# A change to a kernel

A Trainium2 kernel in raw Bass. Each change is traced through the code before it is run; then its result is given, and at the end why.

## The inputs

From the reference program:

~~~python
kernel_name = 'mk_adaln_ffn_d1_seqx_r8_26a2a9'
~~~

The reference program's inputs, by name, type and shape:

~~~text
x: float32 [32, 32, 256]
itok_B_0_7: int32 [32]
L0_cond_Wg: float32 [256, 1024]
L0_cond_Wu: float32 [256, 1024]
L0_cond_Wd: float32 [1024, 256]
L0_cond_Ag: float32 [8, 256, 16]
L0_cond_Bg: float32 [8, 16, 1024]
L0_cond_Au: float32 [8, 256, 16]
L0_cond_Bu: float32 [8, 16, 1024]
L0_cond_Ad: float32 [8, 1024, 16]
L0_cond_Bd: float32 [8, 16, 256]
L0_ffn_ln_w: float32 [256]
L0_ffn_ff_ln_w: float32 [256]
L0_ffn_wq: float32 [256, 2048]
L0_ffn_wk: float32 [256, 512]
L0_ffn_wv: float32 [256, 512]
L0_ffn_wo: float32 [2048, 256]
L0_ffn_wg: float32 [256, 16]
L0_ffn_w1: float32 [16, 256, 256]
L0_ffn_w3: float32 [16, 256, 256]
L0_ffn_w2: float32 [16, 256, 256]
~~~

## The kernel

This version passes the check below. Parts that the changes do not touch are left out, as marked.

~~~python
from contextlib import ExitStack
import numpy as np
import concourse.bass as bass
from concourse import mybir
ALU = mybir.AluOpType
ACT = mybir.ActivationFunctionType
F32 = mybir.dt.float32
F32R = mybir.dt.float32r
BF16 = mybir.dt.bfloat16
I32 = mybir.dt.int32
U32 = mybir.dt.uint32
AX = mybir.AxisListType
P = 128
SEQ = 32
D = 256
KD = D // P
T = 1024
NT = T // P
SPT = P // SEQ
GROUP = 512
NG = T // GROUP
TPG = GROUP // P
X_STEP, XA_STEP, ROWS_STEP = 2, 4, 12
# ... lines 24 to 29 stand in the diff
QPK = HEADS // KVH
KVP = KVH // 2
HALF = KVH * SPT // 2
QKC = (HEADS + KVH) * HD // GROUP
NE, TOPK = 16, 4
EPS = 1e-5
SCALE = 1.0 / 8.0
WG, WU, BG, BU, WD, AD, MCOLS = 0, 256, 512, 640, 768, 1024, 1152
AG, AU, BD, HCOLS = 0, 256, 512, 768
QCHUNKS = (HEADS + 2 * KVH) * HD // GROUP
OCHUNKS = 4
OPARTS = KVP * QPK // 2
ECOLS = 3 * KD * D
ROW, WT, TOKEN = 276, 256, 272
CAP = T // P
SLOTS = NE * T
TRASH = T
ORDER = (0, 1, 2, 3, 4, 5, 13, 14, 15, 6, 7, 8, 9, 10, 11, 12)
NDYN = (T * TOPK + NE * (P - 1)) // P - NE
NBLK = NE + NDYN
HXR, XSR, YR, NACC = 4, 8, 6, 3
ROWS_DVE = NT - 2
TOP, INDEX, FLOATS, HIT, SEL, LESS, COUNT = 1, 2, 3, 4, 5, 6, 7
W13, W13_LO, WCOLS, W2COLS = 0, KD * 2 * D, KD * 4 * D, KD * D
R_THR, R_TRI, R_BLK, R_OFF = 0, 112, 368, 399
RCOLS = 430
C_COS, C_SIN, C_MASK, C_LN, C_FF, C_EXP, C_EPS, CCOLS = 0, 64, 128, 384, 386, 388, 389, 390
def build(nc, x, seq_adapter, cond_head, cond_w, qkv_w, wo_w, gate_w, expert_w, norms, consts, ff_row, route_tab, out):
    with ExitStack() as ctx:
        cursor = [nc.sbuf_base + 31 & ~31]
        def sb(name, shape, dt=F32):
            size = mybir.dt.size(dt) * int(np.prod(shape[1:]))
            t = nc.alloc_sbuf_tensor_at(name, shape, dt, offset=cursor[0])
            cursor[0] += size + 31 & ~31
            assert cursor[0] <= nc.sbuf_usable_end, (name, cursor[0], nc.sbuf_usable_end)
            return t
        def pair(name, shape):
            return sb(name + "_hi", shape, F32R), sb(name + "_lo", shape, F32R)
        def sem(name):
            return ctx.enter_context(nc.semaphore(name))
        def ps(name, shape):
            return ctx.enter_context(nc.psum_tensor(name, shape, F32))
        resid = sb("resid", [P, NT, D])
        ident = sb("ident", [P, P])
        cst = sb("cst", [P, CCOLS])
        staging_at = cursor[0]
        staging = sb("staging", [P, 2, MCOLS])
        seq_ids = sb("seq_ids", [P, NT * SPT], I32)
        part_id = sb("part_id", [P, 1], I32)
# ... lines 79 to 88 left out
        eidx = sb("eidx", [P, NE], I32)
# ... lines 90 to 107 left out
        fill = sb("fill", [P, ROW])
# ... lines 109 to 146 left out
        after = cursor[0]
# ... lines 148 to 155 left out
        ew_raw = [nc.alloc_sbuf_tensor_at(f"ew_raw{e}", [P, W13_LO], F32, offset=qkv_at + 4 * (e * WCOLS + W13_LO)) for e in range(NE)]
        acc_rows = [nc.alloc_sbuf_tensor_at(f"acc_rows{i}", [P, NT, D], F32, offset=qkv_at + 4 * i * NT * D) for i in range(NACC)]
        cursor[0] = qkv_at + 4 * NE * WCOLS
        msilu = sb("msilu", [P, D])
        mact = sb("mact", [P, 2, D])
        mactT = sb("mactT", [P, KD * P])
        cursor[0] = probs_end
        ew2 = sb("ew2", [P, NE, W2COLS])
        xs = nc.alloc_sbuf_tensor_at("xs", [P, XSR, ROW], F32, offset=staging_at)
        assert XSR * ROW <= 2 * MCOLS
        last_oT = [nc.alloc_sbuf_tensor_at(f"last_oT{i}", [P, QPK, P], F32R, offset=cursor[0] - 4 * W2COLS * (NE - 10) + 4 * QPK * P * i)
                   for i in range(2)]
        y = sb("y", [P, YR, D])
        xsT_hi, xsT_lo = pair("xsT", [P, 2, KD * P])
        parts_at = cursor[0]
        tab = sb("tab", [1, RCOLS])
        ends = sb("ends", [1, NE])
        full = sb("full", [1, NE, CAP - 1])
        more = sb("more", [1, NE])
        earlier = sb("earlier", [1, NE, NE])
        end_blk = sb("end_blk", [1, NE])
        step_row = sb("step_row", [1, NE])
        over = sb("over", [1, NDYN, NE])
        passed = sb("passed", [1, NDYN, NE])
        owner = sb("owner", [1, NDYN])
        row_sum = sb("row_sum", [1, NDYN])
        table_end = cursor[0]
        cursor[0] = parts_at
        w2_hi, w2_lo = pair("w2", [P, 2, W2COLS])
        assert cursor[0] >= table_end
        mactT_hi, mactT_lo = pair("mactT", [P, 2, KD * P])
        blk_rows = sb("blk_rows", [1, NDYN], I32)
        blk_exp = sb("blk_exp", [1, NDYN], I32)
        assert cursor[0] <= nc.sbuf_usable_end
        rows_dram = nc.dram_tensor("moe_rows", (SLOTS + P, ROW), F32, kind="Internal").ap()
        acc_dram = [nc.dram_tensor(f"moe_acc{i}", (T + P, D), F32, kind="Internal").ap() for i in range(NACC)]
        ringA = ps("ringA", [P, 2, GROUP])
        ringT = ps("ringT", [P, 2, GROUP])
        wide = ps("wide", [P, 4, GROUP])
        gu = [(ringA[:, 0, :], ringA[:, 1, :]), (ringT[:, 0, :], ringT[:, 1, :])]
        x_in = sem("x_in")
        cst_in = sem("cst_in")
        ids_in = sem("ids_in")
        ident_zero, ident_done = sem("ident_zero"), sem("ident_done")
        powers_set = sem("powers_set")
        mask_step, mask_done = sem("mask_step"), sem("mask_done")
        raw_in = [sem(f"raw_in{i}") for i in range(2)]
        NCH = 1 + MH + QCHUNKS + OCHUNKS + 1
        hi_in = [sem(f"hi_in{i}") for i in range(HI_RING)]
        lo_done = sem("lo_done")
        pair_full = sem("pair_full")
        xT_full, xT_hi_done, xT_lo_done = sem("xT_full"), sem("xT_hi_done"), sem("xT_lo_done")
        xa_full, xa_masked = sem("xa_full"), sem("xa_masked")
        xa_hi_done, xa_lo_done = sem("xa_hi_done"), sem("xa_lo_done")
        da_masked, da_hi_done, da_lo_done = sem("da_masked"), sem("da_hi_done"), sem("da_lo_done")
        silu_done = sem("silu_done")
        act_done, act_zero = sem("act_done"), sem("act_zero")
        act_hi_done = sem("act_hi_done")
        act_lo_done = sem("act_lo_done")
        act_used = sem("act_used")
        c_full = sem("c_full")
        meansq1_done, shifted1_done, rstd1_done = sem("meansq1_done"), sem("shifted1_done"), sem("rstd1_done")
        h_ready = sem("h_ready")
        h2_ready, ff_done, last_rows, wg_scaled = sem("h2_ready"), sem("ff_done"), sem("last_rows"), sem("wg_scaled")
        kl_full = sem("kl_full")
        hT_hi_done, hT_lo_done = sem("hT_hi_done"), sem("hT_lo_done")
        h2T_hi_done, h2T_lo_done = sem("h2T_hi_done"), sem("h2T_lo_done")
        qk_full, qk_read, qk_roped = sem("qk_full"), sem("qk_read"), sem("qk_roped")
        kT_zero, blocks_zero, v_spread = sem("kT_zero"), sem("blocks_zero"), sem("v_spread")
        v_full, v_hi_done, v_lo_done = sem("v_full"), sem("v_hi_done"), sem("v_lo_done")
        qkT_full, qkT_hi_done, qkT_lo_done = sem("qkT_full"), sem("qkT_hi_done"), sem("qkT_lo_done")
        s_full, z_masked, zmax_done, z_shifted = sem("s_full"), sem("z_masked"), sem("zmax_done"), sem("z_shifted")
        prob_done, zsum_done, zinv_done = sem("prob_done"), sem("zsum_done"), sem("zinv_done")
        pT_full, pT_hi_done, pT_lo_done = sem("pT_full"), sem("pT_hi_done"), sem("pT_lo_done")
        o_full, o_normed = sem("o_full"), sem("o_normed")
        oT_full, oT_hi_done, oT_lo_done = sem("oT_full"), sem("oT_hi_done"), sem("oT_lo_done")
        y_full, x1_done = sem("y_full"), sem("x1_done")
        meansq2_done, shifted2_done, rstd2_done = sem("meansq2_done"), sem("shifted2_done"), sem("rstd2_done")
        eidx_done, eidx_f_done = sem("eidx_done"), sem("eidx_f_done")
        route_ready, fill_ready, fill_out, ffw_in, tab_in = (sem(n) for n in ("route_ready", "fill_ready", "fill_out", "ffw_in", "tab_in"))
        acc_set, id_set = sem("acc_set"), sem("id_set")
        FILLS, ACC_SETS = 9, NACC + 1
        logit_full, logit_read = sem("logit_full"), sem("logit_read")
        hit_step = sem("hit_step")
        exp_done = sem("exp_done")
        ginv_done = sem("ginv_done")
        rank_full, placed_done, gates_done = sem("rank_full"), sem("placed_done"), sem("gates_done")
        slot_done = sem("slot_done")
        hx_out = [sem(f"hx_out{i}") for i in range(HXR)]
        ends_full, ends_done = sem("ends_full"), sem("ends_done")
        tab_step, tab_done = sem("tab_step"), sem("tab_done")
        ew_in = [sem(f"ew_in{i}") for i in range(4 + (NE - 4) // 2)]
        ew_hi_done, ew_lo_done = sem("ew_hi_done"), sem("ew_lo_done")
        xs_in = [sem(f"xs_in{i}") for i in range(XSR)]
        xsT_full, xsT_hi_done, xsT_lo_done = sem("xsT_full"), sem("xsT_hi_done"), sem("xsT_lo_done")
        m_full, m_silu, m_act = sem("m_full"), sem("m_silu"), sem("m_act")
        mT_full, mT_done = sem("mT_full"), sem("mT_done")
        mT_hi_done, w2_hi_done, w2_lo_done = sem("mT_hi_done"), sem("w2_hi_done"), sem("w2_lo_done")
        d_full, y_done = sem("d_full"), sem("y_done")
        y_out = [sem(f"y_out{i}") for i in range(NACC)]
        acc_in = [sem(f"acc_in{i}") for i in range(NACC * NT // 2)]
        acc_summed = sem("acc_summed")
        out_rows, out_done = sem("out_rows"), sem("out_done")
        x_dram = x.rearrange("b s d -> (b s) d").rearrange("(t p) d -> p t d", p=P)
        out_dram = out.rearrange("b s d -> (b s) d").rearrange("(t p) d -> p t d", p=P)
        chunks = [(cond_head, head_hi[:, :], head_lo[:, :])]
        chunks += [(cond_w[:, m, :], cw_hi[:, m, :], cw_lo[:, m, :]) for m in range(MH)]
        FIRST_QKV = len(chunks)
        chunks += [(qkv_w[:, c, :], qkvw_hi[:, c, :, :].rearrange("p k n -> p (k n)"),
                    qkvw_lo[:, c, :, :].rearrange("p k n -> p (k n)")) for c in range(QCHUNKS)]
        FIRST_WO = len(chunks)
        per = KVP * QPK // OCHUNKS
        chunks += [(wo_w[:, c * per:(c + 1) * per, :].rearrange("p k n -> p (k n)"),
                    wo_hi[:, c * per:(c + 1) * per, :].rearrange("p k n -> p (k n)"),
                    wo_lo[:, c * per:(c + 1) * per, :].rearrange("p k n -> p (k n)"))
                   for c in range(OCHUNKS)]
        chunks += [(gate_w, wg_hi[:, :, :].rearrange("p k n -> p (k n)"),
                    wg_lo[:, :, :].rearrange("p k n -> p (k n)"))]
        assert len(chunks) == NCH
        def wait(eng, semaphore, value):
            if isinstance(value, int) and value <= 0:
                return
            eng.wait_ge(semaphore, value)
        def load_sem(i):
            return i if i < 4 else 4 + (i - 4) // 2
        def xT_bank(g, k):
            return gu[0][k] if g == 0 else wide[:, 3, :]
        def xa_bank(g, i):
            return gu[1][i] if g == 0 else wide[:, 3, :]
        def attn_bank(t):
            return wide[:, 3, D:2 * D] if isinstance(t, int) and t == 0 else ringT[:, 1, D:2 * D]
        def kl_bank(moe):
            return wide[:, 3 - (moe - (NT - 2)), :] if isinstance(moe, int) and moe >= NT - 2 else ringT[:, 1, :]
        logit_bank, rank_bank = ringA[:, 1, 0:NE], ringA[:, 1, D:D + NE]
        ends_bank = wide[:, 0, 0:NE]
        last_y = wide[:, 0, 0:D]
        gu_bank = [ringT[:, i, :] for i in range(2)]
        down_bank = [wide[:, i, 0:D] for i in range(2)]
        xs_bank = [wide[:, 2 + i, 0:KD * P] for i in range(2)]
        act_bank = [ringA[:, i, 0:KD * P] for i in range(2)]
        def turned(c, part, qT):
            if c > 0:
                return [(qT[:, c - 1, :, :].rearrange("p s (g q) -> p g s q", g=QPK),
                         ringT[:, c % 2, :].rearrange("p (g s q) -> p g s q", g=QPK, s=SPT))]
            bank = ringT[:, 0, :].rearrange("p (a s k) -> p a s k", a=KVP, s=SPT)
            rows = [slice(j * HD, (j + 1) * HD) for j in range(2)]
            return [(kT_blk[row, :, :, part, j, :], bank[row, :, :, :]) for j, row in enumerate(rows)]
        def oT_heads(t, a, part):
            if isinstance(t, int) and t == NT - 1 and a == KVP - 1:
                return last_oT[part][:, :, :]
            return (oT_hi, oT_lo)[part][:, a * QPK:(a + 1) * QPK, :]
        def o_turned(t, a, part):
            return (oT_heads(t, a, part).rearrange("p g (s q) -> p g s q", s=SPT),
                    ringT[:, a % 2, :].rearrange("p (s g q) -> p g s q", s=SPT, g=QPK))
        def lo_part(lo, full, hi):
            return dict(out=lo, in0=full, in1=hi.bitcast(F32), op=ALU.subtract)
        block = ctx.enter_context(nc.Block())
        @block.sync
        def _(sp):
            def raw(n, src, cols):
                wait(sp, lo_done, n - 1)
                sp.dma_start(staging[:, n % 2, 0:cols], src).then_inc(raw_in[n % 2], 16)
            sp.dma_start(x_rows[:, :, :], x_dram[:, 0:TPG, :]).then_inc(x_in, 16)
            raw(0, chunks[0][0], chunks[0][1].shape[-1])
            raw(1, chunks[1][0], chunks[1][1].shape[-1])
            sp.dma_start(seq_ids[:, :], seq_adapter.partition_broadcast(P)).then_inc(ids_in, 16)
            sp.dma_start(cst[:, 0:C_LN], consts).then_inc(cst_in, 16)
            sp.dma_start(cst[:, C_LN:C_EXP], norms).then_inc(cst_in, 16)
            for n in range(2, FIRST_WO + 2):
                raw(n, chunks[n][0], chunks[n][1].shape[-1])
                if n == 3:
                    sp.wait_ge(xT_full, KD)
                    sp.dma_start(x_rows[:, :, :], x_dram[:, TPG:NT, :]).then_inc(x_in, 16)
            sp.wait_ge(fill_ready, 2)
            for i in range(FILLS):
                rows = slice(16 * i * P, min(16 * (i + 1) * P, SLOTS + P))
                n = (rows.stop - rows.start) // P
                sp.dma_start(rows_dram[rows, :].rearrange("(n p) c -> p n c", p=P),
                             fill[:, :].unsqueeze(1).broadcast_to([P, n, ROW])).then_inc(fill_out, 16)
            sp.dma_start(acc_dram[0][T:T + P, :], fill[:, 0:D]).then_inc(acc_set, 16)
            sp.dma_start(acc_dram[0][0:T, :], x.rearrange("b s d -> (b s) d")).then_inc(acc_set, 16)
            for i in range(1, len(acc_dram)):
                sp.dma_start(acc_dram[i].rearrange("(n p) d -> p n d", p=P),
                             fill[:, 0:D].unsqueeze(1).broadcast_to([P, NT + 1, D])).then_inc(acc_set, 16)
# ... lines 340 to 348 left out
            for n in range(FIRST_WO + 2, FIRST_WO + OCHUNKS):
                raw(n, chunks[n][0], chunks[n][1].shape[-1])
            spread_v(1)
            raw(NCH - 1, chunks[NCH - 1][0], chunks[NCH - 1][1].shape[-1])
# ... lines 353 to 360 left out
                sp.dma_start(ew2[:, e, :], expert_w[e, :, W13_LO:]).then_inc(ew_in[load_sem(i)], 16)
            sp.wait_ge(v_full, NT)
            sp.wait_ge(qkT_full, QKC * NT)
            for i in range(6):
                expert_in(i)
            sp.wait_ge(o_full, NT)
            for i in range(6, 8):
                expert_in(i)
            sp.wait_ge(oT_full, KVP * NT)
            expert_in(8)
            sp.wait_ge(y_full, NT)
            sp.dma_start(tab[:, :], route_tab).then_inc(tab_in, 16)
            for i in range(9, 13):
                expert_in(i)
            def rows_in(b):
                if b >= XSR:
                    old = b - XSR
                    sp.wait_ge(y_out[old % NACC], 16 * (old // NACC + 1))
                if b < NE:
                    src = rows_dram[ORDER[b] * T:ORDER[b] * T + P, :]
                else:
                    row = sp.value_load(blk_rows[0:1, b - NE:b - NE + 1], min_val=0, max_val=SLOTS)
                    src = rows_dram[bass.ds(row, P), :]
                sp.dma_start(xs[:, b % XSR, :], src).then_inc(xs_in[b % XSR], 16)
            for i in range(HXR):
                sp.wait_ge(hx_out[i], 16 * TOPK * NT // HXR)
            for b in range(NBLK):
                if b == NE:
                    sp.wait_ge(tab_done, 2)
                rows_in(b)
                if b == XSR - 1:
                    sp.wait_ge(ends_full, 1)
                    for i in range(13, NE):
                        expert_in(i)
            sp.wait_ge(m_full, NBLK)
            acc_tiles = [a.rearrange("(t p) d -> p t d", p=P) for a in acc_dram]
            for i, b in enumerate(range(NBLK - NACC, NBLK)):
                a = b % NACC
                sp.wait_ge(y_out[a], 16 * (b // NACC + 1))
                for h in range(NT // 2):
                    tiles = slice(2 * h, 2 * h + 2)
                    sp.dma_start(acc_rows[a][:, tiles, :], acc_tiles[a][:, tiles, :]).then_inc(acc_in[i * NT // 2 + h], 16)
            for h in range(NT // 2):
                sp.wait_ge(out_rows, h + 1)
                sp.dma_start(out_dram[:, 2 * h:2 * h + 2, :], acc_rows[a][:, 2 * h:2 * h + 2, :]).then_inc(out_done, 16)
            sp.wait_ge(out_done, 16 * (NT // 2))
        @block.gpsimd
# ... lines 408 to 414 stand in the diff
                    pool.iota(eidx[:, :], pattern=[[1, NE]], base=0, channel_multiplier=0).then_inc(eidx_done, 1)
                    pool.iota(part_id[:, :], pattern=[[0, 1]], base=0, channel_multiplier=1).then_inc(mask_step, 1)
                    pool.memset(cst[:, C_EXP:C_EXP + 1], -0.5).then_inc(powers_set, 1)
                    pool.memset(fill[:, :], 0.0).then_inc(fill_ready, 1)
                    pool.memset(cst[:, C_EPS:C_EPS + 1], EPS).then_inc(powers_set, 1)
                    pool.wait_ge(ident_zero, 1)
                    pool.affine_select(out=ident[:, :], in_=ident[:, :], compare_op=ALU.not_equal, fill=1.0,
                                       base=0, pattern=[[-1, P]], channel_multiplier=1).then_inc(ident_done, 1)
            def split(n):
                _src, hi, lo = chunks[n]
                pool.wait_ge(raw_in[n % 2], 16 * (n // 2 + 1))
                pool.wait_ge(hi_in[n % HI_RING], 16 * (n // HI_RING + 1))
                pool.wait_ge(lo_done, n)
                pool.tensor_tensor(**lo_part(lo, staging[:, n % 2, 0:hi.shape[-1]], hi)).then_inc(lo_done, 1)
            for n in range(2, FIRST_WO):
                split(n)
                if n == 2:
# ... lines 432 to 438 stand in the diff
                pool.wait_ge(meansq1_done, TPG * (g + 1))
                pool.tensor_scalar(shifted1[:, cols], meansq1[:, cols], EPS, None, ALU.add).then_inc(shifted1_done, 1)
                pool.wait_ge(shifted1_done, g + 1)
                pool.tensor_tensor(rstd1[:, cols], shifted1[:, cols],
                                   cst[:, C_EXP:C_EXP + 1].broadcast_to([P, TPG]), ALU.pow).then_inc(rstd1_done, 1)
            pool.wait_ge(powers_set, 2)
            row_scales(0)
            pool.wait_ge(rstd1_done, 1)
            def attention_rows(t):
                wait(pool, kl_full, t)
                pool.tensor_tensor(hrow[:, 0, :], resid[:, t, :], rstd1[:, bass.ds(t, 1)].broadcast_to([P, D]),
                                   ALU.mult).then_inc(h_ready, 1)
            def rope_add(t, c):
                pool.wait_ge(qk_read, QKC * t + c + 1)
                wait(pool, qkT_full, QKC * t)
                cos = qc[:, c % 2, :].rearrange("p (h f d) -> p h f d", f=2, d=HD // 2)
                sin = qs[:, c % 2, :].rearrange("p (h f d) -> p h f d", f=2, d=HD // 2)
                rot = qr[:, c, :].rearrange("p (h f d) -> p h f d", f=2, d=HD // 2)
                for f in range(2):
                    last = pool.tensor_tensor(rot[:, :, f, :], cos[:, :, f, :], sin[:, :, 1 - f, :], ALU.add)
                last.then_inc(qk_roped, 1)
            def shift(t, half):
                pool.wait_ge(zmax_done, 2 * t + half + 1)
                zv = z[:, half * 2:half * 2 + 2, :, :].rearrange("p a n k -> p (a n) k")
                pool.tensor_tensor(zv, zv, zmax[:, half * HALF:(half + 1) * HALF].unsqueeze(2).broadcast_to([P, HALF, SEQ]),
                                   ALU.subtract).then_inc(z_shifted, 1)
            def moe_rows(t):
                if t == 0:
                    pool.wait_ge(ffw_in, 16)
                if t >= HXR:
                    pool.wait_ge(hx_out[t % HXR], 16 * TOPK * (t // HXR))
                pool.iota(hx[:, t % HXR, TOKEN:ROW].bitcast(I32), pattern=[[0, ROW - TOKEN]], base=t * P, channel_multiplier=1
                          ).then_inc(id_set, 1)
                pool.wait_ge(x1_done, t + 1)
                if t < ROWS_DVE:
                    pool.tensor_tensor(hx[:, t % HXR, 0:D], resid[:, t, :], ffw[:, :], ALU.mult).then_inc(ff_done, 1)
                pool.wait_ge(meansq2_done, t + 1)
                pool.tensor_tensor(shifted2[:, t:t + 1], meansq2[:, t:t + 1], cst[:, C_EPS:C_EPS + 1], ALU.add).then_inc(shifted2_done, 1)
                pool.wait_ge(shifted2_done, t + 1)
                pool.tensor_tensor(rstd2[:, t:t + 1], shifted2[:, t:t + 1], cst[:, C_EXP:C_EXP + 1], ALU.pow).then_inc(rstd2_done, 1)
                if t < ROWS_DVE:
                    pool.wait_ge(rstd2_done, t + 1)
                    pool.wait_ge(ff_done, t + 1)
                    pool.tensor_tensor(hx[:, t % HXR, 0:D], hx[:, t % HXR, 0:D], rstd2[:, t:t + 1].broadcast_to([P, D]),
                                       ALU.mult).then_inc(h2_ready, 1)
            def scatter(m, k):
# ... lines 485 to 514 left out
            pool.affine_select(out=below_diag[:, :], in_=below_diag[:, :], compare_op=ALU.is_gt, fill=0.0,
                               base=0, pattern=[[1, P]], channel_multiplier=-1).then_inc(route_ready, 1)
            pool.tensor_scalar(before_[:, 0, :], eidx[:, :], float(T // P), None, ALU.mult).then_inc(route_ready, 1)
            def attend(t, moe=True, rows=True, attn=True, wo=False):
# ... lines 519 to 522 left out
                if wo:
                    for c in range(OCHUNKS):
                        load_hi(FIRST_WO + c)
                for half in range(2):
                    shift(t, half)
                if attn:
                    for c in range(QKC):
                        rope_add(t + 1, c)
                        if wo and c in (0, 2):
                            split(FIRST_WO + c // 2)
# ... lines 533 to 538 left out
            for n in range(FIRST_WO + 2, NCH - 1):
# ... lines 540 to 542 left out
            pool.wait_ge(raw_in[n % 2], 16 * (n // 2 + 1))
            pool.tensor_tensor(wg_f[:, :, :], staging[:, n % 2, 0:KD * NE].rearrange("p (k n) -> p k n", k=KD),
                               cst[:, C_FF:C_FF + KD].unsqueeze(2).broadcast_to([P, KD, NE]), ALU.mult).then_inc(wg_scaled, 1)
# ... lines 546 to 580 left out
        def _(act_e):
            def copy(out, in_, scale=None):
                if scale is None:
                    return act_e.activation(out, in_, ACT.Copy)
                return act_e.activation(out, in_, ACT.Copy, scale=scale)
            def x_hi(g, k):
                act_e.wait_ge(xT_full, KD * g + k + 1)
                copy(xT[g][0][:, k, :], xT_bank(g, k)).then_inc(xT_hi_done, 1)
            def xa_hi(g, i):
                act_e.wait_ge(xa_masked, 2 * g + i + 1)
                copy(xa_parts[g][0][:, i, :], xa[:, i, :]).then_inc(xa_hi_done, 1)
            def down_a_hi(g):
                act_e.wait_ge(da_masked, g + 1)
                copy(da_hi[:, :], xa[:, 1, :]).then_inc(da_hi_done, 1)
            def hidden(s):
# ... lines 596 to 600 left out
                copy(act_hi[:, s % 2, :], act[:, s % 2, :]).then_inc(act_hi_done, 1)
            def rows_out(g):
                act_e.wait_ge(c_full, g + 1)
                for i in range(TPG):
                    rows = wide[:, i // 2, (i % 2) * D:(i % 2 + 1) * D]
                    copy(resid[:, g * TPG + i, :], rows)
# ... lines 607 to 609 left out
            def kl_hi(moe, attn):
                if moe is not None:
                    wait(act_e, logit_full, moe)
                    copy(h2T_hi[:, :, :].rearrange("p k n -> p (k n)"), kl_bank(moe)[:, 0:KD * P]).then_inc(h2T_hi_done, 1)
                if attn is not None:
                    for k in range(KD):
                        last = copy(hT_hi[:, k, :], attn_bank(attn)[:, k * P:(k + 1) * P],
                                    cst[:, C_LN + k:C_LN + k + 1])
                    last.then_inc(hT_hi_done, 1)
            def v_part(t):
                act_e.wait_ge(v_full, t + 1)
                wait(act_e, v_spread, 16 * SPT * t)
                copy(v[:, 0, :], ringA[:, 1, :]).then_inc(v_hi_done, 1)
            def residual_square(t):
                act_e.wait_ge(x1_done, t + 1)
                act_e.wait_ge(meansq1_done, NT) if isinstance(t, int) and t == 0 else wait(act_e, meansq2_done, t)
                act_e.activation(squares[:, :], resid[:, t, :], ACT.Square, scale=D ** -0.5,
                                 accum_out=meansq2[:, t:t + 1]).then_inc(meansq2_done, 1)
            def turned_hi(t, chunks_):
                for c in chunks_:
                    act_e.wait_ge(qkT_full, QKC * t + c + 1)
                    for dst, src in turned(c, 0, qT_hi):
                        last = copy(dst, src)
                    last.then_inc(qkT_hi_done, 1)
            def outputs_hi(t, a):
                act_e.wait_ge(oT_full, KVP * t + a + 1)
                copy(*o_turned(t, a, 0)).then_inc(oT_hi_done, 1)
            def exponentials(t):
                for half in range(2):
                    act_e.wait_ge(z_shifted, 2 * t + half + 1)
                    zv = z[:, half * 2:half * 2 + 2, :, :].rearrange("p a n k -> p (a n k)")
                    act_e.activation(zv, zv, ACT.Exp).then_inc(prob_done, 1)
            def probs_hi(t, j):
                act_e.wait_ge(pT_full, 2 * t + j + 1)
                copy(pT_hi[:, j * 4:(j + 1) * 4, :].rearrange("p a n -> p (a n)"), ringT[:, j, :]).then_inc(pT_hi_done, 1)
            def gates_exp(m):
                act_e.wait_ge(hit_step, COUNT * m + LESS)
                act_e.wait_ge(rstd2_done, m + 1)
                if m == 0:
                    act_e.wait_ge(fill_out, 16 * FILLS)
                    act_e.wait_ge(acc_set, 16 * ACC_SETS)
                act_e.activation(ex[:, m, NE:NE + TOPK], ex[:, m, NE:NE + TOPK], ACT.Exp, scale=rstd2[:, m:m + 1],
                                 accum_out=gsum[:, m:m + 1]).then_inc(exp_done, 1)
                act_e.activation(ex[:, m, 0:NE], ex[:, m, 0:NE], ACT.Exp, scale=rstd2[:, m:m + 1]).then_inc(exp_done, 1)
            def attend(t, before=True, moe=True, rows=True):
                if moe:
                    residual_square(t - 2)
                if before:
                    for a in range(1, KVP):
                        outputs_hi(t - 1, a)
                exponentials(t)
                for j in range(2):
                    probs_hi(t, j)
                if t >= 3:
                    gates_exp(t - 3)
                first_turned = 1 if before else 2
                turned_hi(t + 1, range(first_turned))
                v_part(t + 1)
                turned_hi(t + 1, range(first_turned, QKC))
                if rows or moe:
# ... lines 670 to 681 stand in the diff
                    xa_hi(1, s - XA_STEP)
                elif s % MH == 0 and s > 0:
                    down_a_hi(s // MH - 1)
                elif s == MH + 1:
                    rows_out(0)
                elif s == ROWS_STEP:
                    act_e.wait_ge(cst_in, 32)
                    act_e.wait_ge(kl_full, 1)
                    kl_hi(None, 0)
            down_a_hi(1)
            rows_out(1)
            act_e.wait_ge(meansq1_done, NT)
            act_e.wait_ge(kT_zero, 1)
            v_part(0)
            turned_hi(0, range(QKC))
            act_e.wait_ge(kl_full, 2)
            kl_hi(None, 1)
            attend(0, before=False, moe=False)
            attend(1, moe=False)
            attend(2)
            for t in range(3, NT - 2):
                attend(t)
            attend(NT - 2, rows=False)
            def expert_hi(i):
                e = ORDER[i]
                act_e.wait_ge(ew_in[load_sem(i)], 32 if i < 4 else 64)
                copy(ew[:, e, W13:W13_LO], ew_raw[e][:, :]).then_inc(ew_hi_done, 1)
            t = NT - 1
            residual_square(t - 2)
            outputs_hi(t - 1, 1)
            expert_hi(0)
            for a in range(2, KVP):
                outputs_hi(t - 1, a)
            exponentials(t)
            for j in range(2):
                probs_hi(t, j)
            gates_exp(t - 3)
            expert_hi(1)
            act_e.wait_ge(kl_full, NT + 2)
            kl_hi(t - 2, None)
            gates_exp(t - 2)
            outputs_hi(t, 0)
            outputs_hi(t, 1)
            act_e.wait_ge(kl_full, NT + 3)
            kl_hi(t - 1, None)
            outputs_hi(t, 2)
            outputs_hi(t, 3)
# ... lines 729 to 736 left out
            copy(hx[:, t % HXR, 0:D], hx[:, t % HXR, 0:D], rstd2[:, t:t + 1]).then_inc(last_rows, 1)
# ... lines 738 to 740 left out
            copy(ends[:, :], ends_bank[0:1, :]).then_inc(ends_done, 1)
            def rows_hi(b):
                act_e.wait_ge(xsT_full, b + 1)
                wait(act_e, m_full, b - 1)
                copy(xsT_hi[:, b % 2, :], xs_bank[b % 2]).then_inc(xsT_hi_done, 1)
            def silu(b):
                act_e.wait_ge(m_full, b + 1)
                wait(act_e, m_act, b)
                act_e.activation(msilu[:, :], gu_bank[b % 2][:, 0:D], ACT.Silu).then_inc(m_silu, 1)
            def expert_of(b):
                return ORDER[b] if b < NE else act_e.value_load(blk_exp[0:1, b - NE:b - NE + 1], min_val=0, max_val=NE - 1)
            def act_turned_hi(b):
                act_e.wait_ge(mT_full, b + 1)
                wait(act_e, d_full, b - 1)
                copy(mactT_hi[:, b % 2, :], act_bank[b % 2]).then_inc(mT_hi_done, 1)
            def weights_hi(b, e):
                wait(act_e, d_full, b - 1)
                copy(w2_hi[:, b % 2, :], ew2[:, bass.ds(e, 1), :].rearrange("p o n -> p (o n)")).then_inc(w2_hi_done, 1)
            def scaled(b, e):
                act_e.wait_ge(d_full, b + 1)
                if b >= YR:
                    act_e.wait_ge(y_out[(b - YR) % NACC], 16 * ((b - YR) // NACC + 1))
                if b < NE:
                    g = xs[:, b % XSR, WT + e:WT + e + 1]
                else:
                    g = xs[:, b % XSR, bass.ds(e + WT, 1)]
                copy(y[:, b % YR, :], down_bank[b % 2], g).then_inc(y_done, 1)
            rows_hi(0)
            of_block = {b: ORDER[b] for b in range(NE)}
            for b in range(NBLK + 3):
                if b + 1 < NBLK:
                    rows_hi(b + 1)
                if NE + 2 <= b < NBLK + 2:
                    act_turned_hi(b - 2)
                if b >= 3:
                    scaled(b - 3, of_block[b - 3])
                if NE + 1 <= b < NBLK + 1:
                    weights_hi(b - 1, of_block[b - 1])
                if b == NE:
                    act_e.wait_ge(tab_done, 2)
                if NE <= b < NBLK:
                    of_block[b] = expert_of(b)
                if b + 3 < NE:
                    expert_hi(b + 3)
                if b < NBLK:
                    silu(b)
        @block.vector
        def _(dve):
            def first_split(n):
                _src, hi, lo = chunks[n]
                dve.wait_ge(raw_in[n], 16)
                dve.wait_ge(hi_in[n], 16)
                dve.tensor_tensor(**lo_part(lo, staging[:, n, 0:hi.shape[-1]], hi)).then_inc(lo_done, 1)
            def x_low(g, k):
                dve.wait_ge(xT_hi_done, KD * g + k + 1)
                dve.tensor_tensor(**lo_part(xT[g][1][:, k, :], xT_bank(g, k), xT[g][0][:, k, :])).then_inc(xT_lo_done, 1)
            dve.memset(act[:, 0, :], 0.0).then_inc(act_zero, 1)
            x_low(0, 0)
            first_split(0)
            x_low(0, 1)
            dve.wait_ge(ids_in, 16)
            dve.wait_ge(mask_step, 1)
            dve.tensor_copy(part_f[:, :], part_id[:, :]).then_inc(mask_done, 1)
            dve.wait_ge(mask_done, 1)
            dve.tensor_scalar(row_off[:, :], seq_ids[:, :], -float(RANK), part_f[:, 0:1], ALU.mult, ALU.add).then_inc(mask_done, 1)
            dve.wait_ge(mask_done, 2)
            dve.tensor_scalar(below[:, :], row_off[:, :], RANK - 0.5, None, ALU.is_le).then_inc(mask_done, 1)
            dve.wait_ge(mask_done, 3)
            dve.scalar_tensor_tensor(out=amask[:, :], in0=row_off[:, :], scalar=0.0, in1=below[:, :],
                                     op0=ALU.is_ge, op1=ALU.mult).then_inc(mask_done, 1)
            dve.wait_ge(mask_done, 4)
            dve.wait_ge(eidx_done, 1)
            dve.tensor_copy(eidx_f[:, :], eidx[:, :]).then_inc(eidx_f_done, 1)
            first_split(1)
            def masked(dst, g, src):
                picked = amask[:, g * TPG * SPT:(g + 1) * TPG * SPT].unsqueeze(2).broadcast_to([P, TPG * SPT, SEQ])
                return dve.tensor_tensor(dst.rearrange("p (s n) -> p s n", n=SEQ), src.rearrange("p (s n) -> p s n", n=SEQ),
                                         picked, ALU.mult)
            def xa_mask(g, i):
                dve.wait_ge(xa_full, 2 * g + i + 1)
                masked(xa[:, i, :], g, xa_bank(g, i)).then_inc(xa_masked, 1)
            def xa_low(g, i):
                dve.wait_ge(xa_hi_done, 2 * g + i + 1)
                dve.tensor_tensor(**lo_part(xa_parts[g][1][:, i, :], xa[:, i, :], xa_parts[g][0][:, i, :])).then_inc(xa_lo_done, 1)
            def down_a(g):
                dve.wait_ge(act_used, MH * (g + 1))
                wait(dve, meansq1_done, TPG * g)
                masked(xa[:, 1, :], g, wide[:, 2, :]).then_inc(da_masked, 1)
                dve.wait_ge(da_hi_done, g + 1)
                dve.tensor_tensor(**lo_part(da_lo[:, :], xa[:, 1, :], da_hi[:, :])).then_inc(da_lo_done, 1)
            def hidden(s):
                dve.wait_ge(silu_done, s + 1)
                dve.tensor_tensor(act[:, s % 2, :], silu_g[:, s % 2, :], gu[s % 2][1], ALU.mult).then_inc(act_done, 1)
                dve.wait_ge(act_hi_done, s + 1)
                dve.tensor_tensor(**lo_part(act_lo[:, s % 2, :], act[:, s % 2, :], act_hi[:, s % 2, :])).then_inc(act_lo_done, 1)
            def kl_lo(moe, attn):
                if moe is not None:
                    dve.tensor_tensor(**lo_part(h2T_lo[:, :, :].rearrange("p k n -> p (k n)"), kl_bank(moe)[:, 0:KD * P],
                                                h2T_hi[:, :, :].rearrange("p k n -> p (k n)"))).then_inc(h2T_lo_done, 1)
                if attn is not None:
                    for k in range(KD):
                        last = dve.scalar_tensor_tensor(
                            out=hT_lo[:, k, :], in0=attn_bank(attn)[:, k * P:(k + 1) * P],
                            scalar=cst[:, C_LN + k:C_LN + k + 1], in1=hT_hi[:, k, :].bitcast(F32),
                            op0=ALU.mult, op1=ALU.subtract)
                    last.then_inc(hT_lo_done, 1)
            def rope_products(t, c):
# ... lines 848 to 851 left out
                for dst, col in ((qc, C_COS), (qs, C_SIN)):
                    table = cst[:, col:col + HD].unsqueeze(1).broadcast_to([P, heads, HD])
# ... lines 854 to 862 left out
            def turned_low(t, c):
                dve.wait_ge(qkT_hi_done, QKC * t + c + 1)
                for (hi, src), (lo, _src) in zip(turned(c, 0, qT_hi), turned(c, 1, qT_lo)):
                    last = dve.tensor_tensor(**lo_part(lo, src, hi))
# ... lines 867 to 913 left out
            def mask_scores(t, half):
                dve.wait_ge(s_full, 2 * t + half + 1)
                pairs = slice(half * 2, half * 2 + 2)
                mask = cst[:, C_MASK:C_MASK + 2 * P].unsqueeze(1).broadcast_to([P, 2, 2 * P])
# ... lines 918 to 1173 left out
        def _(pe):
# ... lines 1175 to 1179 left out
            def turn_x(g, k):
# ... lines 1181 to 1183 left out
                for i in range(TPG):
                    mm = pe.transpose(xT_bank(g, k)[:, i * P:(i + 1) * P], x_rows[:, i, k * P:(k + 1) * P], ident[:, :])
# ... lines 1186 to 1232 left out
            def rows_turned(moe, attn):
                if moe is not None:
                    pe.wait_ge(x1_done, moe + 1)
                    for k in range(KD):
                        mm = pe.transpose(kl_bank(moe)[:, k * P:(k + 1) * P], resid[:, moe, k * P:(k + 1) * P], ident[:, :])
                if attn is not None:
                    pe.wait_ge(h_ready, attn + 1)
                    for k in range(KD):
                        mm = pe.transpose(attn_bank(attn)[:, k * P:(k + 1) * P], hrow[:, 0, k * P:(k + 1) * P], ident[:, :])
# ... lines 1242 to 1260 left out
            def turn_qk(t, c):
# ... lines 1262 to 1268 left out
                for n in range(GROUP // P):
                    mm = pe.transpose(ringT[:, c % 2, n * P:(n + 1) * P], qr[:, c, n * P:(n + 1) * P], ident[:, :])
# ... lines 1271 to 1283 left out
            def turn_p(t, j, before):
# ... lines 1285 to 1291 left out
                for a in range(KVP):
                    n = j * 4 + a
                    rows = z[:, n // 2, (n % 2) * SPT:(n % 2 + 1) * SPT, :].rearrange("p s k -> p (s k)")
                    mm = pe.transpose(ringT[:, j, a * P:(a + 1) * P], rows, ident[:, :])
# ... lines 1296 to 1306 left out
            def turn_o(t, a):
# ... lines 1308 to 1319 left out
                for s in range(SPT):
                    mm = pe.transpose(ringT[:, a % 2, s * P:(s + 1) * P], o_rows[:, s, a, :], ident[:, :])
                mm.then_inc(oT_full, 1)
            def attention_out(t, part, attn=True):
# ... lines 1324 to 1328 left out
                elif part == 0:
                    pe.wait_ge(oT_lo_done, KVP * (t + 1))
                    if isinstance(t, int) and t == 0:
                        pe.wait_ge(lo_done, FIRST_WO + OCHUNKS)
# ... lines 1333 to 1342 left out
            def unread_products(n, bank):
                for _ in range(n):
                    pe.matmul(bank, ident[:, :], resid[:, 0:2, :].rearrange("p t d -> p (t d)"), start=True, stop=True,
# ... lines 1346 to 1348 left out
            pe.wait_ge(ident_done, 1)
# ... lines 1350 to 1512 left out
            def rows_in_turned(b):
                pe.wait_ge(xs_in[b % XSR], 16 * (b // XSR + 1))
                wait(pe, xsT_lo_done, b - 1)
                for k in range(KD):
                    mm = pe.transpose(xs_bank[b % 2][:, k * P:(k + 1) * P], xs[:, b % XSR, k * P:(k + 1) * P], ident[:, :])
# ... lines 1518 to 1528 left out
            def act_turn(b):
                pe.wait_ge(m_act, b + 1)
                wait(pe, mT_done, b - 1)
                for k in range(KD):
                    mm = pe.transpose(act_bank[b % 2][:, k * P:(k + 1) * P], mact[:, b % 2, k * P:(k + 1) * P], ident[:, :])
# ... lines 1534 to 1578 left out
def lay_out(inputs):
    def ktiles(w):
        return w.reshape(-1, P, w.shape[-1]).transpose(1, 0, 2)
    i = {k: np.asarray(v) for k, v in inputs.items()}
    def adapters(w):
        return w.transpose(1, 0, 2).reshape(w.shape[1], NAD * RANK)
# ... lines 1585 to 1613 left out
def kernel(**inputs):
# ... lines 1615 to 1618 left out
    args = [nc.dram_tensor(f"in_{n}", laid[n].shape, mybir.dt.from_np(laid[n].dtype), kind="ExternalInput").ap() for n in _INPUTS]
    out = nc.dram_tensor("out_0", inputs["x"].shape, F32, kind="ExternalOutput").ap()
# ... lines 1621 to 1623 left out
~~~

## The check

Each version is built for the chip and then run in the instruction-level simulator with its race detector on. The run must end, and the outputs must be finite and agree with the reference within bounds. A version can fail by a data race, a semaphore race, a deadlock, NaN or inf, wrong values, a read of memory that it has not written, or a refusal by the build. The simulator fills memory that was never written with NaN and refuses most reads of bytes that still belong to an earlier tile.

## Change 1, to the kernel above

~~~diff
--- before.py
+++ after.py
@@ -24,6 +24,7 @@
 HID = 1024
 MH = HID // P
 HI_RING = 5
+ACT_HI = range(1, 4)
 NAD = 8
 RANK = 16
 HEADS, KVH, HD = 32, 8, 64
@@ -408,7 +409,7 @@
         def _(pool):
             def load_hi(n):
                 pool.dma_start(chunks[n][1], chunks[n][0]).then_inc(hi_in[n % HI_RING], 16)
-            for n in range(4):
+            for n in (0, *range(ACT_HI.stop, 6)):
                 load_hi(n)
                 if n == 0:
                     pool.memset(ident[:, :], 0.0).then_inc(ident_zero, 1)
@@ -432,7 +433,7 @@
                     pool.wait_ge(fill_ready, 1)
                     pool.iota(fill[:, TOKEN:ROW].bitcast(I32), pattern=[[0, ROW - TOKEN]], base=TRASH, channel_multiplier=1
                               ).then_inc(fill_ready, 1)
-                if n + 2 < FIRST_WO:
+                if 6 <= n + 2 < FIRST_WO:
                     load_hi(n + 2)
             def row_scales(g):
                 cols = slice(g * TPG, (g + 1) * TPG)
@@ -670,12 +671,20 @@
                     act_e.wait_ge(kl_full, t + 3)
                     kl_hi(t - 2 if moe else None, t + 2 if rows else None)
                 outputs_hi(t, 0)
+            def first_hi(n):
+                _src, hi, _lo = chunks[n]
+                act_e.wait_ge(raw_in[n % 2], 16 * (n // 2 + 1))
+                copy(hi, staging[:, n % 2, 0:hi.shape[-1]]).then_inc(hi_in[n % HI_RING], 16)
             for k in range(KD):
                 x_hi(0, k)
+            first_hi(1)
             for i in range(2):
                 xa_hi(0, i)
+            first_hi(2)
             for s in range(MH * NG):
                 hidden(s)
+                if s == 0:
+                    first_hi(3)
                 if X_STEP <= s < X_STEP + KD:
                     x_hi(1, s - X_STEP)
                 elif XA_STEP <= s < XA_STEP + 2:
~~~

### Trace

1. The hunks, in order.
 - Constants: `ACT_HI = range(1, 4)` is added. `HI_RING` stays 5.
 - Pool prologue: the loop goes from `range(4)` to `(0, *range(ACT_HI.stop, 6))`. It touches `chunks[n][1]` (the hi buffers) and `hi_in[n % 5]`.
 - Pool split loop: the refill guard goes from `n + 2 < FIRST_WO` to `6 <= n + 2 < FIRST_WO`.
 - Scalar engine: `first_hi(n)` is defined. It waits on `raw_in[n % 2]`, reads `staging[:, n % 2, ...]`, writes `hi` and increments `hi_in[n % 5]` by 16.
 - Scalar engine: calls `first_hi(1)`, `first_hi(2)` and `first_hi(3)` are placed after `x_hi(0, k)`, after `xa_hi(0, i)` and after `hidden(0)`.

2. Does every chunk still get its hi part exactly once? `ACT_HI.stop` is 4, so the prologue issues n = 0, 4, 5. The scalar engine makes 1, 2, 3. The loop `for n in range(2, FIRST_WO)` has `FIRST_WO` = 1 + 8 + QCHUNKS. With HEADS 32, KVH 8 and HD 64, QCHUNKS = 48*64/512 = 6, so `FIRST_WO` = 15. Split 2 and split 3 load nothing (4 and 5 fail the guard), split 4 loads 6, and split 12 loads 14. Chunks 0 to 14 are each covered once.

3. Is `copy(hi, staging[...])` legal, and is its source the right one? It is a scalar-engine activation Copy from SBUF float32 into SBUF float32r, and existing lines such as `copy(act_hi[:, s % 2, :], act[:, s % 2, :])` have the same operand kinds. `raw(n, chunks[n][0], ...)` puts the source in slot n % 2. For n = 1, `raw_in[1] >= 16`; for n = 2, `raw_in[0] >= 32`; for n = 3, `raw_in[1] >= 32`. These are the first fill of slot 1 and the second fill of each slot. The low part is then computed as staging minus hi from the same buffer, so the pair still sums to the weight.

4. Can staging be overwritten while `first_hi` reads it? raw(3) reuses slot 1 after `wait(sp, lo_done, 2)`. lo_done = 2 needs `first_split(1)`, which has `dve.wait_ge(hi_in[1], 16)`, reached only once `first_hi(1)` has completed. raw(4) needs lo_done 3, hence split(2), hence `hi_in[2] >= 16`. raw(5) needs split(3) and `hi_in[3] >= 16`. Each read ends before the refill.

5. Does the new placement form a cycle? The vector engine runs x_low(0,0), first_split(0), x_low(0,1), then later first_split(1). The scalar engine does both x_hi, then `first_hi(1)`, which needs only raw(1), issued with no wait. So first_split(1) proceeds, after which xa_mask can feed `xa_hi`. `first_hi(2)` needs raw(2), which needs lo_done 1. `first_hi(3)` follows hidden(0) and needs raw(3), which needs lo_done 2. The matmul waits behind hidden(0) are left out; chunk 1 is the first cond_w slice, and nothing printed makes hidden(0) need chunk 3. Pool blocks in split(3) until `first_hi(3)`, and its rope or row work comes later. No cycle shows.

6. Now the ring semaphores, one residue at a time. Residue 1: `first_hi(1)` adds 16, then load_hi(6) adds 16 after split(4). split(4) has `pool.wait_ge(lo_done, 4)`, which covers first_split(1), so the wait for 16 on `hi_in[1]` is already past. Residue 2: load_hi(7) comes after split(5), later than split(2) on the same Pool queue. Residue 3: load_hi(8) comes after split(6). Residue 4: load_hi(4) in the prologue, load_hi(9) after split(7). These four keep a second increment behind the first wait.

7. Residue 0: chunk 0 and chunk 5 both use `hi_in[0]`, since 5 % 5 = 0. The prologue issues load_hi(0), then the n == 0 block, load_hi(4) and load_hi(5). What orders load_hi(5) behind the consumer of chunk 0? The consumer is `first_split(0)`: `dve.wait_ge(raw_in[0], 16)`, `dve.wait_ge(hi_in[0], 16)`. The only Pool wait between the two loads is `pool.wait_ge(ident_zero, 1)`, met by Pool's own memset. It does not look at `hi_in[0]` or `lo_done`.

8. Did the earlier code have such an order? There load_hi(5) followed split(3), which has `pool.wait_ge(lo_done, 3)`, and lo_done ≥ 1 implies first_split(0) ran. The narrower guard and the prologue that now reaches chunk 5 removed exactly that edge. At most four loads were in flight at the start, on residues 0 to 3; now 0 and 5 are in flight together.

9. Can the wait pass wrongly? Each DMA adds sixteen separate ones as its engines finish. The Trainium skill's DMA page says that with two DMAs in flight on one semaphore, an early engine of the second can fill the count for the first, and that nothing orders DMAs across the sixteen engines. So `hi_in[0] >= 16` can be met by, say, 14 increments from chunk 0 and 2 from chunk 5. `head_hi` may then be incompletely written when `lo_part` reads it. Being on one Pool queue does not help, because issue order there is not completion order. The later wait in split(5), `16 * (5 // 5 + 1)` = 32, is the full sum and is sound; only the wait at 16 is exposed.

10. Do the hi buffers collide instead? Chunk 0 writes `head_hi`, chunk 4 writes `cw_hi[:, 3, :]`, chunk 5 writes `cw_hi[:, 4, :]`: separate slices. The layout of these tensors is left out. No direct write-write clash shows.

11. A compute instruction now increments by 16, and `hi_in[1]` to `hi_in[3]` mix compute and DMA increments. The skill says compute semaphores go by 1 while DMA ones go by 16. That wording on compute does not show a larger step being refused, so a build refusal stays a smaller risk.

12. Weighing. Hi coverage, staging reuse and engine progress close. The open fault is the unordered pair of increments from load_hi(0) and load_hi(5) against the wait for 16 on `hi_in[0]`. It exists on every schedule as a missing order and comes near the kernel's start. A plain data race on `head_hi` is its consequence, but the semaphore is what is ambiguous first. The forecast is a semaphore race, with a build refusal over the compute increment as the lesser possibility.

Verdict before the run: it fails with a semaphore race (chance of passing: 7 in 100).

### Result

The version failed with a semaphore race.

~~~text
SemaphoreRace: DVE (I-3371) waits for semaphore $110 hi_in0 >= 16, which can be met by Pool (I-851) (incremented it to 16) and also by Pool (I-863) (incremented it to 32): on hardware the wait may pass after either.
~~~

## Trying a fix

Step 7 found it: DVE's wait `hi_in0 >= 16` belongs to `first_split(0)`; Pool I-851 is `load_hi(0)` and I-863, reaching 32, is `load_hi(5)`. Issuing chunk 5 after `split(3)`, behind `lo_done >= 3`, restores step 8's edge without another semaphore.

~~~diff
--- before.py
+++ after.py
@@ -410,5 +410,5 @@
             def load_hi(n):
                 pool.dma_start(chunks[n][1], chunks[n][0]).then_inc(hi_in[n % HI_RING], 16)
-            for n in (0, *range(ACT_HI.stop, 6)):
+            for n in (0, *range(ACT_HI.stop, 5)):
                 load_hi(n)
                 if n == 0:
@@ -434,5 +434,5 @@
                     pool.iota(fill[:, TOKEN:ROW].bitcast(I32), pattern=[[0, ROW - TOKEN]], base=TRASH, channel_multiplier=1
                               ).then_inc(fill_ready, 1)
-                if 6 <= n + 2 < FIRST_WO:
+                if 5 <= n + 2 < FIRST_WO:
                     load_hi(n + 2)
             def row_scales(g):
~~~

Chunks 0 and 4 load in the prologue, 1 to 3 stay on the scalar engine, and 5 to 14 follow splits 3 to 12, so each loads once. Every reused `hi_in` then has its earlier wait behind it through `lo_done` or Pool order. `split(5)` still waits for 32. The remaining risk is a fault the race hid: a left-out dependence behind `hidden(0)`, or a buffer overlap for the early chunk 4. Both look unlikely. Chance of passing: 88 in 100.

The patched version stopped with an error in the simulator.

~~~text
RuntimeError: Attempt to update semaphore #111 hi_in1 in software dma but it must start at 0 and instead its value is 16
~~~

### A second try, on top of the first

The semaphore race no longer shows; the first patch stood up to it but left trace step 11's mixed increments. `first_hi(1)` adds 16 to `hi_in[1]` from the scalar engine, and Pool's DMA for chunk 6 is then its first DMA, finding 16 where 0 is required. `hi_in[2]` and `hi_in[3]` repeat the slip. The scalar copies need a semaphore of their own. Counting the printed `sem` calls from `hi_in0` = 110 puts `out_done` at 255, so none of the 256 is spare. Chunks 1 to 3 leave the DMA ring, and numbering the remaining loads 0, 1, 2 onward lets four ring semaphores serve, which frees one. Chunk 5, load 2, could return to the prologue, but the first patch's order is kept.

~~~diff
--- before.py
+++ after.py
@@ -24,5 +24,5 @@
 HID = 1024
 MH = HID // P
-HI_RING = 5
+HI_RING = 4
 ACT_HI = range(1, 4)
 NAD = 8
@@ -204,4 +204,5 @@
         NCH = 1 + MH + QCHUNKS + OCHUNKS + 1
         hi_in = [sem(f"hi_in{i}") for i in range(HI_RING)]
+        hi_copied = sem("hi_copied")
         lo_done = sem("lo_done")
         pair_full = sem("pair_full")
@@ -278,4 +279,9 @@
                 return
             eng.wait_ge(semaphore, value)
+        def hi_sem(n):
+            if n in ACT_HI:
+                return hi_copied, n - ACT_HI.start + 1
+            k = max(n - len(ACT_HI), 0)
+            return hi_in[k % HI_RING], 16 * (k // HI_RING + 1)
         def load_sem(i):
             return i if i < 4 else 4 + (i - 4) // 2
@@ -409,5 +415,5 @@
         def _(pool):
             def load_hi(n):
-                pool.dma_start(chunks[n][1], chunks[n][0]).then_inc(hi_in[n % HI_RING], 16)
+                pool.dma_start(chunks[n][1], chunks[n][0]).then_inc(hi_sem(n)[0], 16)
             for n in (0, *range(ACT_HI.stop, 5)):
                 load_hi(n)
@@ -425,5 +431,5 @@
                 _src, hi, lo = chunks[n]
                 pool.wait_ge(raw_in[n % 2], 16 * (n // 2 + 1))
-                pool.wait_ge(hi_in[n % HI_RING], 16 * (n // HI_RING + 1))
+                pool.wait_ge(*hi_sem(n))
                 pool.wait_ge(lo_done, n)
                 pool.tensor_tensor(**lo_part(lo, staging[:, n % 2, 0:hi.shape[-1]], hi)).then_inc(lo_done, 1)
@@ -675,5 +681,5 @@
                 _src, hi, _lo = chunks[n]
                 act_e.wait_ge(raw_in[n % 2], 16 * (n // 2 + 1))
-                copy(hi, staging[:, n % 2, 0:hi.shape[-1]]).then_inc(hi_in[n % HI_RING], 16)
+                copy(hi, staging[:, n % 2, 0:hi.shape[-1]]).then_inc(hi_sem(n)[0], 1)
             for k in range(KD):
                 x_hi(0, k)
@@ -799,5 +805,5 @@
                 _src, hi, lo = chunks[n]
                 dve.wait_ge(raw_in[n], 16)
-                dve.wait_ge(hi_in[n], 16)
+                dve.wait_ge(*hi_sem(n))
                 dve.tensor_tensor(**lo_part(lo, staging[:, n, 0:hi.shape[-1]], hi)).then_inc(lo_done, 1)
             def x_low(g, k):
~~~

Each `hi_in` semaphore now takes only DMA increments from zero, and `hi_copied` counts 1, 2, 3 from one engine in order. Load k + 4 is issued after load k was waited for: chunk 7 follows `split(5)`, and chunks 15 to 18 take four different semaphores. The semaphore total is unchanged. The risks are a left-out line that still uses the old ring arithmetic, and a fault beyond the point where the last run stopped. Chance of passing: 85 in 100.

The patched version passed the check.

The run confirms the patched version in the simulator; it was not run on a chip. The patch cures both faults: chunks 1 to 3 stay on the scalar engine, and chunk 4 stays early. It gives up the early load of chunk 5, which the new numbering would allow in the prologue again. That no semaphore is spare rests on consecutive numbering, which no run tested. The ring of four and `hi_copied` were tested only together.

## Why change 1 failed

A second DMA's increment of a semaphore, where the wait for the first does not count it, must be ordered behind that wait, or behind the increments which that wait counted. Before the change, `pool.wait_ge(lo_done, 3)` in `split(3)` gave that order.

The second rule came from the next run: a semaphore that Pool's software DMA increments must still be 0 at its first DMA. The DMA page of the Trainium skill likewise asks for one dedicated semaphore that is 0 at first DMA use. Before the change, only DMAs incremented `hi_in`.

The result on a chip could be wrong. The same page says a DMA posts its 16 increments from engines that finish independently, and two DMAs in flight on one semaphore can fill the count early. `first_split(0)` could then read an incomplete `head_hi` (not run).

The trace in hindsight. Steps 7 to 9 decided the first failure, and they hold. Recounted: `FIRST_WO` is 15, the other four residues are ordered by the splits, and `split(5)` waits for 32.

Step 6 examined residues 1 to 3 for order only, and there the order was sound. Step 11 saw that compute and DMA increments were mixed there, but weighed the size of the increment rather than the value that the first DMA finds. The run of the first try showed that the mixing is a fault in itself, reported by the simulator and not as a refusal by the build.

Step 5 rested partly on left-out matmul waits before `hidden(0)`, and step 10 on the left-out layout. The patched version keeps the scalar copies and the early load of chunk 4 and passes, so neither left-out part hid a failure for it.

To carry over. When DMA loads are moved ahead in a prologue that uses a ring of semaphores, take each index modulo the ring size and check that the next load on the same semaphore is issued after the consumer's wait on the earlier load, or after the increments which that wait counts. When some of the loads become compute copies, give those a semaphore of their own and recount the ring.
